# A change to a kernel

A Trainium2 kernel in raw Bass. Each change is traced through the code before it is run; then its result is given, and at the end why.

## The inputs

From the reference program:

~~~python
kernel_name = 'mk_vit_tower_cls_d1_tok_img768_r4_7d6f1a'
~~~

The reference program's inputs, by name, type and shape:

~~~text
x: float32 [16, 3, 96, 96]
cls_tok: float32 [1, 1, 192]
L0_tok_ln_gamma: float32 [3840]
L0_tok_ln_beta: float32 [3840]
L0_tok_W: float32 [3840, 192]
L0_tok_b: float32 [192]
L0_attn_w_q: float32 [192, 192]
L0_attn_b_q: float32 [192]
L0_attn_w_k: float32 [192, 192]
L0_attn_b_k: float32 [192]
L0_attn_w_v: float32 [192, 192]
L0_attn_b_v: float32 [192]
L0_attn_w_o: float32 [192, 192]
L0_attn_b_o: float32 [192]
L0_attn_bias_table: float32 [257, 12]
L0_ffn_router_w: float32 [192, 8]
L0_ffn_w_gate: float32 [8, 192, 192]
L0_ffn_w_up: float32 [8, 192, 192]
L0_ffn_w_down: float32 [8, 192, 192]
L0_ffn_ws_gate: float32 [192, 768]
L0_ffn_ws_up: float32 [192, 768]
L0_ffn_ws_down: float32 [768, 192]
L0_ffn_sg_w: float32 [192, 1]
L0_ffn_sg_b: float32 [1]
~~~

## The kernel

This version passes the check below. Parts that the changes do not touch are left out, as marked.

~~~python
from contextlib import ExitStack
import concourse.bass as bass
from concourse import mybir
F32 = mybir.dt.float32
F16 = mybir.dt.float16
ALU = mybir.AluOpType
ACT = mybir.ActivationFunctionType
AX = mybir.AxisListType
P = 128
IMAGES, POSITIONS, D = 16, 37, 192
N = IMAGES * POSITIONS
HALF = N // 2
TILES = 5
NPAD = TILES * P
# ... lines 15 to 17 left out
INNER, RING, RK = 6, 2, 96
CHUNKS = INNER + RING
# ... lines 20 to 22 left out
BLOCK = GROUPS * POSITIONS
QROWS = 64 + POSITIONS
PAIRS = IMAGES // 2
HV = HD + 1
VW = GROUPS * HV
# ... lines 28 to 30 left out
QC, KC, VC, OC, RC = 0, 384, 768, 960, 1152
AW = RC + 9
QA, KA, QB, KB, VP = 0, 128, 256, 384, 512
RP = VP + RC - VC
PW = RP + 9
CROWS = 97
EXPERTS, HID, SHARED = 8, 192, 768
FT = (SHARED + EXPERTS * HID) // P
ST = SHARED // P
PIECES = 3
# ... lines 41 to 47 stand in the diff
CONSTS = 128 + 2 * CHUNKS + 1 + D + GROUPS + EXPERTS
FRONT = 3 * P
NORMS = ((0, range(0, 5), 5), (10, range(0, 3), 10), (10, range(3, 5), 15), (20, range(0, 3), 20),
         (20, range(3, 5), 25))
def half_block(i):
    return ((0, 0), (1, 0), (0, 1), (1, 1))[i] if i < 4 else divmod(i, 2)
def f_expert(f):
    pair, k = divmod(f - ST, 3)
    return (2 * pair, 2 * pair + 1) if k == 1 else (2 * pair + k // 2, 2 * pair + k // 2)
def kq_product(f):
    half, r = divmod(f, 4)
# ... lines 59 to 61 left out
def vit_kernel(nc, x_inner, x_ring, w_inner, w_ring, gb, consts, j_rev, ind, tok_b, cls, tab,
               aw_a, aw_b, aw_c, f_a, f_b, f_d, gate_rows, out):
    with ExitStack() as ctx:
# ... lines 65 to 68 left out
        PS = ctx.enter_context(nc.psum_tensor("PS", [P, 8, 512], F32))
# ... lines 70 to 85 left out
        jrev = sb("jrev", [QROWS, POSITIONS])
# ... lines 87 to 89 left out
        tabs = sb("tabs", [QROWS, POSITIONS, HEADS])
# ... lines 91 to 101 left out
        jrep = sb("jrep", [QROWS, 6, POSITIONS], F16)
        mkf = sb("mkf", [QROWS, QROWS])
        mksum = sb("mksum", [QROWS, POSITIONS])
        mk = sb("mk", [QROWS, QROWS], F16)
        csum = sb("csum", [P, D])
        small = sb("small", [P, 48, TILES])
        t1 = sb("t1", [P, TILES, D])
        h1 = sb("h1", [P, TILES, D])
        h2 = sb("h2", [P, TILES, D])
        hn = sb("hn", [P, TILES, 256])
        bst = sb("bst", [P, TILES, 6])
        mv = sb("mv", [P, TILES, 2])
# ... lines 114 to 117 left out
        CA, CC = wef[:, 0:NPAD], wef[0:CROWS, NPAD:2 * NPAD]
# ... lines 119 to 135 left out
        PT = xhl[0:BLOCK, 0:PAIRS * LANES * QROWS].rearrange("p (b r q) -> p b r q", b=PAIRS, r=LANES)
        rden = sb("rden", [QROWS, PAIRS // 2, 2 * LANES, GROUPS])
        cn = xs[0:QROWS, 0:PAIRS * 256].rearrange("p (b d) -> p b d", b=PAIRS)
        PC = PT_ * P
        stage = sb("stage", [P, 4 * PC + PT_ * D])
        piece0 = sb("piece0", [P, 3 * PC + PT_ * D])
        def stages(p):
            r = (stage, stage, xhl)[p]
            ab = r[:, 0:4 * PC].rearrange("p (k g c) -> p k g c", k=2, g=2)
            return ab[:, 0], ab[:, 1], r[:, 4 * PC:4 * PC + PT_ * D].rearrange("p (f d) -> p f d", f=PT_)
        def split(p):
            r = (piece0, slab, xsq)[p]
            up = r[:, 0:3 * PC].bitcast(F16).rearrange("p (k g c) -> p k g c", k=3, g=2)
            dn = r[:, 3 * PC:3 * PC + PT_ * D].bitcast(F16).rearrange("p (k f d) -> p k f d", k=2, f=PT_)
            return up[:, 0], up[:, 1], up[:, 2], dn[:, 0], dn[:, 1]
        Gb = xs[:, 0:EXPERTS * N].rearrange("p (e n) -> p e n", e=EXPERTS)
        g8 = whl[:, 0:480].rearrange("p (k t e) -> p k t e", k=12, t=TILES)
        lg = whl[:, 480:525].rearrange("p (t e) -> p t e", t=TILES)
        Gf = whl[:, 525:565].rearrange("p (t e) -> p t e", t=TILES)
# ... lines 155 to 171 left out
        names = """p_sq p_st p_bw p_main p_bias p_t p_k p_q p_v p_s p_pt p_av p_ct p_wo p_r p_gt p_gu p_dn p_end
                   a_first a_xh a_xsq a_s0 a_ring a_bw a_sqr a_cs a_aw a_wh a_sqrt a_hi a_k a_q a_v a_exp a_pth a_chi a_dup a_sig a_gt
                   a_fw a_pre a_silu a_ah
                   v_one v_ind v_pad v_aw0 v_jm v_jr v_xl v_fold v_wl v_awl v_mk v_stat v_h v_hn v_lo  v_kb v_sg v_max v_sub
                   v_cn v_rd v_lg v_dif v_gate v_gx v_fw v_hf v_acc v_fin v_al v_bn
                   g_one g_vz g_v1 g_rows g_fw g_sg g_al""".split()
        S = {n: sem(n) for n in names}
        def bank(b, rows=P):
# ... lines 180 to 207 left out
        def pair_cols(C, p, rows):
            c0 = 2 * p * POSITIONS
            return C[0:rows, c0:c0 + 2 * POSITIONS].rearrange("p (b q) -> p b q", b=2)
        def context_bank(i):
            return (6, 4, 5, 7)[i]
        def pair_queries(b, pr, k, rows):
            c0 = (2 * pr + k) * QROWS
            return PS[0:rows, b, c0:c0 + 2 * 64].rearrange("p (b q) -> p b q", b=2)[:, :, 0:POSITIONS]
        block = ctx.enter_context(nc.Block())
        @block.sync
        def _(sp):
# ... lines 219 to 239 left out
                sp.dma_start(v_rows[h * HALF:h * HALF + VFULL, :].rearrange("(t p) c -> p t c", p=VTILE),
                             vsrc[:, 3 * h:3 * h + 2].rearrange("p t g r c -> p t (g r c)")).then_inc(d_vw[h], 16)
                sp.wait_ge(S["a_v"], 3 * h + 3)
                sp.dma_start(v_rows[h * HALF + VFULL:(h + 1) * HALF, :],
                             vsrc[0:HALF - VFULL, 3 * h + 2].rearrange("p g r c -> p (g r c)")).then_inc(d_vw[h], 16)
            def values_in(h):
                sp.wait_ge(d_vw[h], 32)
                if h == 0:
# ... lines 248 to 254 stand in the diff
                if p == 0:
                    sp.wait_ge(d_aw, 80)
                if p == 1:
                    for h in range(2):
                        values_out(h)
                        values_in(h)
                    sp.wait_ge(S["p_av"], PAIRS)
                    sp.wait_ge(S["a_fw"], 6)
                    sp.wait_ge(S["a_pre"], 3)
                    sp.wait_ge(S["v_fw"], 3)
                    sp.wait_ge(S["g_fw"], 3)
# ... lines 266 to 269 left out
                sp.dma_start(sd, f_d[:, p * PT_:(p + 1) * PT_, :]).then_inc(d_f[p], 16)
# ... lines 271 to 279 left out
            sp.wait_ge(S["v_fin"], TILES)
# ... lines 281 to 283 left out
        def _(pe):
            mm = nc.tensor.matmul
            def beta_rows(i):
# ... lines 287 to 293 left out
                for n, (j, K, w) in enumerate(parts, 10 * i):
                    q = 32 * (n % 4)
                    last = mm(PS[q:q + 32, 2, 0:D], gbflat[0:K, j + 1:j + 33], w, start=(n < 4), stop=(n >= 28))
                if i == 3:
                    last.then_inc(S["p_bw"], 1)
            def square_rows(i):
# ... lines 300 to 302 left out
                K = P if i < 3 else RK
                for half in (0, 1):
                    for j in (2 * i, 2 * i + 1):
                        q = 32 * (j % 4)
                        last = mm(PS[q:q + 32, 6 + half, 0:HALF], one[0:K, :].to_broadcast([K, 32]),
                                  xsqv[0:K, j, half * HALF:(half + 1) * HALF], start=(j < 4), stop=(j >= 4))
                if i == 3:
                    last.then_inc(S["p_sq"], 1)
            def patches(i):
                if i == 0:
                    pe.wait_ge(S["a_cs"], 1)
                K = P if i < 3 else RK
# ... lines 315 to 318 left out
                for j in (2 * i, 2 * i + 1):
# ... lines 320 to 322 left out
                    for t in range(TILES):
# ... lines 324 to 328 left out
                        last = mm(o[:, 0:D], xh[0:K, j, tok], wl[0:K, j, :], start=False, stop=(j == CHUNKS - 1),
                                  skip_group_check=True)
                if i == 3:
                    last.then_inc(S["p_main"], 1)
# ... lines 333 to 337 left out
            for t in range(TILES):
                last = mm(PS[:, 1, t:t + 1], sqrows[:, t * P:(t + 1) * P], one[:, :], start=(t == 0), stop=True,
                          skip_group_check=True)
            last.then_inc(S["p_st"], 1)
            pe.wait_ge(S["a_bw"], 3)
            pe.wait_ge(d_rows, 80)
            for t in range(TILES):
# ... lines 345 to 347 left out
            def keep_warm(bank, n):
                for _ in range(n):
                    mm(PS[:, bank, :], WAh[:, 0:P], WAh[:, 0:512], start=True, stop=True)
            pe.wait_ge(S["a_aw"], 5)
            for name, count, n in (("v_stat", 5, 8), ("v_h", TILES + 3, 6), ("v_stat", 10, 6), ("v_stat", 11, 4)):
                pe.wait_ge(S[name], count)
                keep_warm(1, n)
            def transposes(n, banks, tiles):
                for t in tiles:
                    pe.wait_ge(S["v_hn"], TILES * n + t + 1)
                    oa = PS[:, banks[0], t * P:(t + 1) * P] if t < 3 else PS[:, banks[2], (t - 3) * P:(t - 2) * P]
                    ob = PS[:, banks[1], t * P:(t + 1) * P] if t < 3 else PS[:, banks[2], (t - 1) * P:t * P]
                    nc.tensor.transpose(oa, hn[:, t, 0:P], ident)
                    pe.wait_ge(S["a_dup"], TILES * n + t + 1)
                    nc.tensor.transpose(ob, hn[:, t, P:2 * P], ident).then_inc(S["p_t"], 1)
            transposes(0, (1, 2, 0), range(3))
            keep_warm(7, 3)
# ... lines 365 to 371 left out
            def kq_pass(f, i):
# ... lines 373 to 376 left out
                last = mm(PS[:, kq_bank(f), 0:HALF], wparts(c0, c0 + P)[i],
                          xparts(slice(half * HALF, (half + 1) * HALF))[i], start=(i == 0), stop=(i == 4))
                if i == 4:
                    last.then_inc(S["p_q" if q else "p_k"], 1)
            for passes in ((0, 1), (2,), (3,), (4,)):
                for f in range(4):
                    for i in passes:
# ... lines 384 to 390 left out
            def values(i):
# ... lines 392 to 399 left out
                for k, (w, x) in enumerate(zip(wparts(VP, VP + D), xparts(values_tokens(i)))):
                    last = mm(values_bank(i), x, w, start=(k == 0 and i not in (1, 4)), stop=(k == 4),
                              skip_group_check=True)
                last.then_inc(S["p_v"], 1)
            def scores(u):
                if u >= 1:
                    pe.wait_ge(S["v_sub"], u)
                for r in range(LANES):
                    mm(PS[0:QROWS, 3 + r, 0:SCOLS], mk[:, :], jrep[:, :, :].rearrange("p h k -> p (h k)"),
                       start=True, stop=False, skip_group_check=True)
                for pair in range(2):
                    for bi in (0, 1):
                        b = 2 * (2 * u + pair) + bi
                        tok = slice(b * POSITIONS, (b + 1) * POSITIONS)
                        for g in range(GROUPS):
                            for r in range(LANES):
                                rows = slice(32 * r, 32 * r + 32)
                                col = pair * BLOCK + g * POSITIONS
                                last = mm(PS[64 * bi:64 * bi + POSITIONS, 3 + r, col:col + POSITIONS],
                                          Q32[rows, g // 2, tok], K32[rows, g, tok], start=False, stop=True,
                                          skip_group_check=True)
                last.then_inc(S["p_s"], 1)
            def pt(p):
# ... lines 423 to 428 left out
                for r in range(LANES):
                    last = nc.tensor.transpose(PS[0:BLOCK, (7, 0)[p % 2], r * QROWS:(r + 1) * QROWS],
                                               prob[:, u % 2, r, pair * BLOCK:(pair + 1) * BLOCK],
                                               ident[0:QROWS, 0:QROWS])
                last.then_inc(S["p_pt"], 1)
            def av(p):
# ... lines 435 to 440 left out
                for r in range(LANES):
                    for bi in (0, 1):
                        q0, q1 = (0, 64) if bi == 0 else (64, QROWS)
                        c0 = (p % 2) * LANES * VW + r * VW
                        last = mm(PS[q0:q1, 1 + p // 2 % 2, c0:c0 + VW], PT[:, p, r, q0:q1],
                                  vv[:, 2 * p + bi, :, r * HV:(r + 1) * HV],
                                  start=(p % 2 == 0 and r == 0), stop=True, skip_group_check=True)
                last.then_inc(S["p_av"], 1)
            def ct(p):
                pe.wait_ge(S["v_cn"], p + 1)
                pe.wait_ge(S["g_one"], 2)
                if p == 0:
                    pe.wait_ge(S["v_sub"], 4)
                if p == 6:
                    pe.wait_ge(S["a_pth"], PAIRS)
                b = context_bank(p // 2)
                c0 = (p % 2) * 2 * QROWS
                nc.tensor.transpose(PS[:, b, c0:c0 + QROWS], cn[:, p, 0:P], ident[0:QROWS, 0:QROWS])
                nc.tensor.transpose(PS[:, b, c0 + QROWS:c0 + 2 * QROWS], cn[:, p, P:2 * P],
                                    ident[0:QROWS, 0:QROWS]).then_inc(S["p_ct"], 1)
            def wo(t):
                need = min(2 * (t + 1), PAIRS)
                pe.wait_ge(S["a_chi"], need)
                if t == 4:
                    pe.wait_ge(S["g_rows"], 2)
                tok = slice(t * P, (t + 1) * P)
                mm(attention_out(t), CA[:, tok], awst[:, 0, OC:OC + D], start=(t in (0, 2, 3)), stop=False,
                   skip_group_check=True)
                last = mm(attention_out(t), CC[:, tok], awst[0:CROWS, 2, OC:OC + D], start=False, stop=True,
                          skip_group_check=True)
                last.then_inc(S["p_wo"], 1)
# ... lines 472 to 480 left out
            scores(0)
            values(2)
            for f in (4, 5, 6):
                kq_second(f)
            scores(1)
            kq_second(7)
            for t in (3, 4, 5):
# ... lines 488 to 518 stand in the diff
                pe.wait_ge(S["v_lo"], 8)
                for t in range(TILES):
                    tok = slice(t * P, (t + 1) * P)
                    for k, (x, w) in enumerate(zip(yparts(tok, CROWS), wparts(RP, RP + 9))):
                        mm(PS[:, 7, 9 * t:9 * t + 9], x, w, start=(t == 0 and k == 0), stop=False,
                           skip_group_check=True)
# ... lines 525 to 549 stand in the diff
                else:
                    pe.wait_ge(S["a_gt"], 1)
                for t in (range(4) if k == 0 else (4,)):
                    last = nc.tensor.transpose(PS[0:EXPERTS, 7, t % 4 * P:(t % 4 + 1) * P], Gf[:, t, :], ident)
                last.then_inc(S["p_gt"], 1)
            def down(f):
                pe.wait_ge(S["a_ah"], max(2 * f + 2, 4))
                pe.wait_ge(S["g_al"], min(max(2 * f + 2, 4), 2 * FT - 1))
                if f == FT - 1:
# ... lines 559 to 561 left out
                if f == ST:
                    pe.wait_ge(S["v_acc"], TILES)
                Dh, Dl = split(f // PT_)[3:]
                for t in range(TILES):
                    tok = slice(t * P, (t + 1) * P)
                    o = PS[:, t // 2, D * (t % 2):D * (t % 2) + D]
                    for k, (a, w) in enumerate(((ah, Dh), (al, Dh), (ah, Dl))):
                        last = mm(o, a[:, f % ABUF, tok], w[:, f % PT_, :], start=(f in (0, ST) and t % 2 == 0 and k == 0),
                                  stop=(f in (ST - 1, FT - 1) and k == 2), skip_group_check=True)
# ... lines 571 to 584 stand in the diff
                    down(f - 2)
        @block.scalar
        def _(act):
            A = nc.scalar.activation
            def squares(i):
                act.wait_ge(d_x[i], 16)
                K = P if i < 3 else RK
                for j in (2 * i, 2 * i + 1):
                    A(xsqv[0:K, j, 0:N], xsv[0:K, j, :], ACT.Square,
                      scale=cntroot[0:K, j:j + 1]).then_inc(S["a_xsq"], 1)
            def pixels(i):
                act.wait_ge(d_x[i], 16)
                K = P if i < 3 else RK
                A(xh[0:K, 2 * i:2 * i + 2, 0:N], xsv[0:K, 2 * i:2 * i + 2, :], ACT.Copy,
                  scale=SPIX).then_inc(S["a_xh"], 1)
# ... lines 600 to 616 left out
            def first_shift(i):
                act.wait_ge(d_w[i], 16)
                if i < 3:
                    for j in (2 * i, 2 * i + 1):
                        A(we[:, j, :], slabv[:, 0, j, :], ACT.Identity, scale=gbs[:, 0, j:j + 1]).then_inc(S["a_s0"], 1)
                else:
                    for j in range(RING):
                        A(we[0:RK, INNER + j, :], wring[0:RK, j, :], ACT.Identity,
                          scale=gbs[0:RK, 0, 30 + j:31 + j]).then_inc(S["a_ring"], 1)
            def weights_high(i):
                K = P if i < 3 else RK
# ... lines 628 to 631 left out
                A(wh[0:K, 2 * i:2 * i + 2, 0:D], we[0:K, 2 * i:2 * i + 2, :], ACT.Copy, scale=SPW).then_inc(S["a_wh"], 1)
# ... lines 633 to 649 left out
            for k, (W, rows) in enumerate(((WAh, slice(0, P)), (WB, slice(0, P)), (WC, slice(0, CROWS)))):
                for q in (0, 1):
                    for g in (0, 1):
                        A(lane_cols(W[rows, (QA, KA)[q]:(QA, KA)[q] + P], g), head_cols(rows, k, q, g), ACT.Copy,
                          scale=SW).then_inc(S["a_aw"], 1)
                A(third_packed(W[rows, QB:VP]), third_cols(rows, k), ACT.Copy, scale=SW).then_inc(S["a_aw"], 1)
            for k, (W, rows) in enumerate(((WAh, slice(0, P)), (WB, slice(0, P)), (WC, slice(0, CROWS)))):
                A(W[rows, VP:PW], awst[rows, k, VC:AW], ACT.Copy, scale=SW).then_inc(S["a_aw"], 1)
# ... lines 658 to 665 left out
            act.wait_ge(S["p_main"], 1)
            A(csum[:, :], PS[:, 0, 0:D], ACT.Copy).then_inc(S["a_cs"], 1)
            def ffn_high(p, q):
                if q == 0:
                    act.wait_ge(d_f[p], 48)
                Ah, _, Bw, Dh, _ = split(p)
                k, m = divmod(q, 2)
                W, st = (Ah, Bw, Dh)[k], stages(p)[k]
# ... lines 674 to 680 stand in the diff
                A(st[:, part], st[:, part], ACT.Copy, scale=SW).then_inc(S["a_pre"], 1)
            def root(k):
                row, tiles, ready = NORMS[k]
                act.wait_ge(S["v_stat"], ready)
                A(small[:, row + 1, tiles[0]:tiles[-1] + 1], small[:, row, tiles[0]:tiles[-1] + 1],
                  ACT.Sqrt).then_inc(S["a_sqrt"], 1)
            def high_parts(n, banks, part):
                a, b = ((PS[:, banks[0], 0:FRONT], PS[:, banks[1], 0:FRONT]) if part == 0 else
                        (PS[:, banks[2], 0:2 * P], PS[:, banks[2], 2 * P:4 * P]))
                cols = slice(0, FRONT) if part == 0 else slice(FRONT, NPAD)
                act.wait_ge(S["p_t"], TILES * n + (3, 5)[part])
                if n == 1 and part == 0:
                    act.wait_ge(S["p_v"], VTILES)
                A(XAh[:, cols], a, ACT.Copy, scale=SX).then_inc(S["a_hi"], 1)
                A(XB[:, cols], b, ACT.Copy, scale=SX).then_inc(S["a_hi"], 1)
            def copies(n, tiles):
                for t in tiles:
                    act.wait_ge(S["v_hn"], TILES * n + t + 1)
                    A(hn[:, t, D:256], hn[:, t, P:D], ACT.Copy).then_inc(S["a_dup"], 1)
            def kq_high(f):
# ... lines 701 to 705 left out
                if q:
                    A(Q32[:, g, cols], PS[:, kq_bank(f), 0:HALF], ACT.Copy, scale=QKS / XW).then_inc(S["a_q"], 1)
                else:
                    A(K32[:, 0, cols], PS[:, kq_bank(f), 0:HALF], ACT.Copy, scale=keven[:, :])
                    A(K32[:, 1, cols], PS[:, kq_bank(f), 0:HALF], ACT.Copy, scale=kodd[:, :]).then_inc(S["a_k"], 1)
            def values_copy(t):
                act.wait_ge(S["p_v"], (2, 2, 3, 5, 5, 6)[t])
                if t == 0:
                    act.wait_ge(S["g_v1"], 1)
                o = values_bank(t)
                A(vsrc[0:o.shape[0], t, :, :, 0:HD], o.rearrange("p (r g d) -> p g r d", r=LANES, g=GROUPS), ACT.Copy,
                  scale=1.0 / XW).then_inc(S["a_v"], 1)
# ... lines 718 to 726 stand in the diff
            A(small[:, 46, 0:1], one[:, :], ACT.Exp)
            copies(0, (3, 4))
            kq_high(0)
            kq_high(2)
            kq_high(3)
            high_parts(0, (1, 2, 0), 1)
            values_copy(0)
            values_copy(1)
            ffn_high(0, 2)
            values_copy(2)
            kq_high(4)
            def exps(u):
# ... lines 739 to 741 left out
                A(prob[:, u % 2], sdif[:, u % 2], ACT.Exp, scale=1.0 / (4 * QKS)).then_inc(S["a_exp"], 1)
# ... lines 743 to 745 left out
            ffn_high(0, 3)
# ... lines 747 to 749 left out
            ffn_high(0, 4)
            def ctx_high(i):
                act.wait_ge(S["p_ct"], 2 * i + 2)
                for k, (C, rows) in enumerate(((CA, P), (CC, CROWS))):
                    for pr in (0, 1):
                        last = A(pair_cols(C, 2 * i + pr, rows), pair_queries(context_bank(i), pr, k, rows), ACT.Copy)
                last.then_inc(S["a_chi"], 2)
            def weights_copy(p):
# ... lines 758 to 779 stand in the diff
            A(small[:, 46, 0:1], one[:, :], ACT.Silu)
            def alpha_tanh():
                act.wait_ge(S["v_lg"], 1)
                A(small[:, 31, :], lg[:, :, 8], ACT.Tanh, scale=0.5).then_inc(S["a_sig"], 1)
            def gate_tanh():
                act.wait_ge(S["v_dif"], 1)
                A(small[:, 30, :], small[:, 36, :], ACT.Tanh, scale=0.5).then_inc(S["a_sig"], 1)
            def silu_step(i):
                act.wait_ge(S["p_gu"], i + 1)
                if i >= 2:
                    act.wait_ge(S["v_hf"], i - 1)
                A(silu[:, i % 2, :], PS[:, 3 + 2 * (i % 2), 0:HALF], ACT.Silu, scale=1.0 / XW).then_inc(S["a_silu"], 1)
# ... lines 792 to 800 left out
                A(GT[:, c0:c1], PS[0:EXPERTS, 7, 0:c1 - c0], ACT.Copy).then_inc(S["a_gt"], 1)
            silu_step(0)
            copies(1, (3, 4))
            high_parts(1, (0, 1, 2), 1)
            for i in range(2 * FT + 1):
                if 0 <= i - 1 - GATE_STEP < 2:
                    gate_copy(i - 1 - GATE_STEP)
                if 1 <= i < 2 * FT:
# ... lines 809 to 817 stand in the diff
                if i in range(8, 20, 2):
                    ffn_high(2, (i - 8) // 2)
        @block.gpsimd
        def _(pool):
            G = nc.gpsimd
            G.memset(vhl[0:BLOCK, :], 0.0).then_inc(S["g_vz"], 1)
            pool.wait_ge(S["p_bw"], 1)
            pool.wait_ge(S["v_fold"], 3 * 2 * (SHIFTS - 1))
# ... lines 826 to 833 left out
            pool.wait_ge(S["g_one"], 2)
            G.memset(YC[64:P, :], 0.0).then_inc(S["g_rows"], 1)
            pool.wait_ge(S["g_rows"], 1)
            G.memset(CA[:, N:NPAD], 0.0)
            G.memset(CC[:, N:NPAD], 0.0).then_inc(S["g_rows"], 1)
            def ffn_low(q, scaled):
                Ah, Al, _, Dh, Dl = split(0)
                k, m = divmod(q, 2)
# ... lines 842 to 847 stand in the diff
            ffn_low(5, 3)
            def gated(i):
                f, half = divmod(i, 2)
                n = i - 2 * ST
                pool.wait_ge(d_g[f_expert(f)[0]], 16)
                pool.wait_ge(S["a_silu"], i + 1)
                if n >= 2:
                    pool.wait_ge(S["v_hf"], i - 1)
                cols = slice(half * HALF, (half + 1) * HALF)
                G.tensor_tensor(sgate[:, i % 2, :], silu[:, i % 2, :], Gb[:, f_expert(f)[0], cols],
                                ALU.mult).then_inc(S["g_sg"], 1)
# ... lines 859 to 866 left out
            for i in range(2 * FT):
                if 2 * ST <= i < 2 * FT - 2 and not two_experts(i // 2):
# ... lines 869 to 872 left out
        def _(dve):
# ... lines 874 to 887 left out
            def pixels_low(i):
                K = P if i < 3 else RK
                dve.wait_ge(S["a_xh"], i + 1)
                V.scalar_tensor_tensor(out=xl[0:K, 2 * i:2 * i + 2, 0:N], in0=xsv[0:K, 2 * i:2 * i + 2, :], scalar=SPIX,
                                       in1=xh[0:K, 2 * i:2 * i + 2, 0:N], op0=ALU.mult,
                                       op1=ALU.subtract).then_inc(S["v_xl"], 1)
            dve.wait_ge(d_gb, 16)
            def weights_low(i):
                K = P if i < 3 else RK
                dve.wait_ge(S["a_wh"], i + 1)
                V.scalar_tensor_tensor(out=wl[0:K, 2 * i:2 * i + 2, :], in0=we[0:K, 2 * i:2 * i + 2, :], scalar=SPW,
                                       in1=wh[0:K, 2 * i:2 * i + 2, 0:D], op0=ALU.mult,
                                       op1=ALU.subtract).then_inc(S["v_wl"], 1)
            def fold(i):
                dve.wait_ge(d_w[i], 16)
                for s in range(1, SHIFTS):
                    for j in (2 * i, 2 * i + 1):
# ... lines 905 to 908 left out
                        V.scalar_tensor_tensor(out=we[:, j, :], in0=slabv[:, s, j, :],
                                               scalar=gbs[:, 0, s * INNER + j:s * INNER + j + 1], in1=we[:, j, :],
                                               op0=ALU.mult, op1=ALU.add).then_inc(S["v_fold"], 1)
# ... lines 912 to 919 left out
            two = (slice(0, POSITIONS), slice(64, QROWS))
            for r in two:
                V.tensor_reduce(mksum[r, :], tabs[r, :, :], AX.X, ALU.add).then_inc(S["v_jm"], 1)
                V.tensor_scalar(jrep[r, :, :], jrev[r, :].unsqueeze(1).to_broadcast([POSITIONS, 6, POSITIONS]),
                                16.0, None, ALU.mult).then_inc(S["v_jr"], 1)
            dve.wait_ge(S["v_jm"], 3)
            for r in two:
                for c0 in (0, 64):
                    V.tensor_scalar(mkf[r, c0:c0 + POSITIONS], mksum[r, :], 16.0 / HEADS, None,
                                    ALU.mult).then_inc(S["v_jm"], 1)
# ... lines 930 to 935 left out
            V.tensor_scalar(kodd[:, :], kscale, -1.0 / SK, None, ALU.mult).then_inc(S["v_jm"], 1)
            V.tensor_scalar(keven[:, :], kscale, 1.0 / SK, 1.0 / XW, ALU.mult, ALU.add).then_inc(S["v_jm"], 1)
            low_of = ((WAl, WAh, slice(0, P)), (WB, WB, slice(64, P)), (WC, WC, slice(96, CROWS)))
            def queries_keys_low(k):
                W, hi, rows = low_of[k]
                dve.wait_ge(S["a_aw"], 5 * k + 5)
                for q in (0, 1):
                    c0 = (QA, KA)[q]
                    for g in (0, 1):
                        V.scalar_tensor_tensor(out=lane_cols(W[rows, c0:c0 + P], g), in0=head_cols(rows, k, q, g),
                                               scalar=SW, in1=lane_cols(hi[rows, c0:c0 + P], g), op0=ALU.mult,
                                               op1=ALU.subtract).then_inc(S["v_awl"], 1)
                V.scalar_tensor_tensor(out=third_packed(W[rows, QB:VP]), in0=third_cols(rows, k), scalar=SW,
                                       in1=third_packed(hi[rows, QB:VP]), op0=ALU.mult,
                                       op1=ALU.subtract).then_inc(S["v_awl"], 1)
            def values_low(k):
                W, hi, rows = low_of[k]
                dve.wait_ge(S["a_aw"], 16 + k)
                V.scalar_tensor_tensor(out=W[rows, VP:PW], in0=awst[rows, k, VC:AW], scalar=SW, in1=hi[rows, VP:PW],
                                       op0=ALU.mult, op1=ALU.subtract).then_inc(S["v_awl"], 1)
            def ffn_low(p, q):
                Ah, Al, Bw, Dh, Dl = split(p)
# ... lines 958 to 964 stand in the diff
                queries_keys_low(k)
            values_low(0)
            stat = [0]
            def step(instruction):
                instruction.then_inc(S["v_stat"], 1)
                stat[0] += 1
                dve.wait_ge(S["v_stat"], stat[0])
            def rsqrt(k, scale=1.0):
                row, tiles, ready = NORMS[k]
                v, sd, r, a, b, rs, o = (small[:, row + i, tiles[0]:tiles[-1] + 1] for i in (0, 1, 2, 3, 4, 5, 9))
# ... lines 975 to 981 stand in the diff
            nmean, nsq = small[:, 6, :], small[:, 7, :]
            def centred(t):
                V.scalar_tensor_tensor(out=t1[:, t, :], in0=csum[:, :], scalar=small[:, 6, t:t + 1],
                                       in1=PS[:, 3 + t // 2, 256 * (t % 2):256 * (t % 2) + D], op0=ALU.mult,
                                       op1=ALU.add).then_inc(S["v_h"], 1)
            dve.wait_ge(S["p_main"], 1)
            step(V.tensor_scalar(nmean, PS[:, 3:6, :].rearrange("p a (b c) -> p (a b) c", b=2)[:, 0:TILES, D],
                                 -1.0 / PATCH_DIM, None, ALU.mult))
            V.tensor_tensor(nsq, nmean, nmean, ALU.mult).then_inc(S["v_stat"], 1)
# ... lines 991 to 996 left out
            step(V.tensor_scalar(small[:, 8, :], PS[:, 1, 0:TILES], 1.0 / (32 * PATCH_DIM), None,
                                 ALU.mult))
            step(V.scalar_tensor_tensor(out=small[:, 3, :], in0=nsq, scalar=-1.0 / SPIX ** 2, in1=small[:, 8, :],
                                        op0=ALU.mult, op1=ALU.add))
# ... lines 1001 to 1004 left out
            def residual(n, op, tiles):
                src = (h1, h2)[n]
                for t in tiles:
                    op(t).then_inc(S["v_h"], 1)
                for t in tiles:
                    dve.wait_ge(S["v_h"], TILES * (n + 1) + t + 1)
# ... lines 1011 to 1021 left out
            def normed(n, tiles):
                src, row = (h1, h2)[n], 10 * (n + 1)
                for t in tiles:
                    V.tensor_scalar(hn[:, t, 0:D], src[:, t, :], mv[:, t, 0:1], small[:, row + 9, t:t + 1],
                                    ALU.subtract, ALU.mult).then_inc(S["v_hn"], 1)
            def low_parts(n, banks, part):
                a, b = ((PS[:, banks[0], 0:FRONT], PS[0:64, banks[1], 0:FRONT]) if part == 0 else
                        (PS[:, banks[2], 0:2 * P], PS[0:64, banks[2], 2 * P:4 * P]))
                cols = slice(0, FRONT) if part == 0 else slice(FRONT, NPAD)
                for k, (dst, src, hi) in enumerate(((XAl[:, cols], a, XAh[:, cols]),
                                                     ((XC, YC)[n][0:64, cols], b, XB[0:64, cols]))):
                    dve.wait_ge(S["a_hi"], 4 * n + (k + 1 if part == 0 else 4))
                    V.scalar_tensor_tensor(out=dst, in0=src, scalar=SX, in1=hi, op0=ALU.mult,
                                           op1=ALU.subtract).then_inc(S["v_lo"], 1)
            dve.wait_ge(S["v_h"], TILES)
            def add_patches(t):
                dve.wait_ge(S["p_bias"], (2, 2, 4, 4, 5)[t])
                return V.scalar_tensor_tensor(
                    out=h1[:, t, :], in0=t1[:, t, :], scalar=small[:, 9, t:t + 1],
                    in1=PS[:, (6, 6, 7, 7, 2)[t], D * (t % 2):D * (t % 2) + D], op0=ALU.mult, op1=ALU.add)
# ... lines 1042 to 1047 left out
            def keys_third(f):
                _, _, half = kq_product(f)
                dve.wait_ge(S["p_k"], 2 * half + 2)
                V.tensor_scalar(K32[:, 2, half * HALF:(half + 1) * HALF], PS[:, kq_bank(f), 0:HALF], 0.5 / XW, None,
                                ALU.mult).then_inc(S["v_kb"], 1)
            rsqrt(2)
            low_parts(0, (1, 2, 0), 0)
# ... lines 1055 to 1058 left out
            low_parts(0, (1, 2, 0), 1)
            def differences(u):
                dve.wait_ge(S["p_s"], u + 1)
                s = PS[0:QROWS, 3:7, 0:SCOLS].rearrange("p r (h k) -> p r h k", k=POSITIONS)
                V.tensor_reduce(mx[:, u % 2], s, AX.X, ALU.max).then_inc(S["v_max"], 1)
                dve.wait_ge(S["v_max"], u + 1)
                if u >= 2:
                    dve.wait_ge(S["a_exp"], u - 1)
                V.tensor_tensor(sdif[:, u % 2].rearrange("p r (h k) -> p r h k", k=POSITIONS), s,
                                mx[:, u % 2].unsqueeze(3).to_broadcast([QROWS, LANES, 6, POSITIONS]),
                                ALU.subtract).then_inc(S["v_sub"], 1)
            def normalise(i):
                dve.wait_ge(S["p_av"], 2 * i + 2)
                o = PS[0:QROWS, 1 + i % 2, 0:2 * LANES * VW].rearrange("p (r g c) -> p r g c", r=2 * LANES,
                                                                              g=GROUPS)
                V.reciprocal(rden[:, i], o[:, :, :, HD]).then_inc(S["v_rd"], 1)
                dve.wait_ge(S["v_rd"], i + 1)
                V.tensor_tensor(cn[:, 2 * i:2 * i + 2, 0:D].rearrange("p k (r g d) -> p k r g d", r=LANES, g=GROUPS),
                                o[:, :, :, 0:HD].rearrange("p (k r) g d -> p k r g d", k=2),
                                rden[:, i].rearrange("p (k r) g -> p k r g", k=2).unsqueeze(4).to_broadcast(
                                    [QROWS, 2, LANES, GROUPS, HD]), ALU.mult).then_inc(S["v_cn"], 2)
            differences(0)
            keys_third(5)
            ffn_low(0, 2)
# ... lines 1083 to 1092 stand in the diff
                    out=h2[:, t, :], in0=attention_out(t),
                    scalar=1.0, in1=h1[:, t, :], op0=ALU.mult, op1=ALU.add)
            residual(1, add_attention, (0, 1))
            V.memset(ah[:, :, N:NPAD], 0.0)
            V.memset(al[:, :, N:NPAD], 0.0).then_inc(S["v_pad"], 1)
            residual(1, add_attention, (2,))
            variances(3)
            normalise(3)
            rsqrt(3)
            dve.wait_ge(S["p_t"], TILES)
# ... lines 1103 to 1111 stand in the diff
                gate[0] += 1
                dve.wait_ge(S["v_gate"], gate[0])
            def over8(v):
                return v.unsqueeze(2).to_broadcast([P, TILES, 8])
            m1, s1, m2, s2, dif, both = (small[:, i, :] for i in (32, 33, 34, 35, 36, 37))
            l8 = lg[:, :, 0:8]
            rank = cst_rank[:, :].unsqueeze(1).to_broadcast([P, TILES, 8])
            def choose_first():
                dve.wait_ge(S["p_r"], 1)
                V.tensor_scalar(lg[:, :, :], PS[:, 7, 0:9 * TILES].rearrange("p (t e) -> p t e", t=TILES), 1.0 / XW,
                                None, ALU.mult).then_inc(S["v_lg"], 1)
# ... lines 1123 to 1125 left out
                gstep(V.tensor_tensor(g8[:, 3], g8[:, 2], rank, ALU.mult))
                gstep(V.tensor_reduce(s1, g8[:, 3], AX.X, ALU.max))
                gstep(V.tensor_tensor(g8[:, 4], rank, over8(s1), ALU.is_equal))
            def second_largest():
                gstep(V.scalar_tensor_tensor(out=g8[:, 5], in0=g8[:, 4], scalar=-3e38, in1=l8, op0=ALU.mult,
# ... lines 1131 to 1134 left out
            def choose_second():
                gstep(V.tensor_tensor(g8[:, 7], g8[:, 6], rank, ALU.mult))
                gstep(V.tensor_reduce(s2, g8[:, 7], AX.X, ALU.max))
                gstep(V.tensor_tensor(g8[:, 8], rank, over8(s2), ALU.is_equal))
            def gate_split():
                dve.wait_ge(S["a_sig"], 1)
                V.tensor_scalar(small[:, 38, :], small[:, 31, :], 0.5 / (SH * SW), 0.5 / (SH * SW), ALU.mult,
                                ALU.add).then_inc(S["v_gate"], 1)
                gate[0] += 1
                gstep(V.tensor_scalar(both, small[:, 31, :], -0.25, 0.25, ALU.mult, ALU.add))
            def gate_values():
                dve.wait_ge(S["a_sig"], 2)
                gstep(V.tensor_tensor(small[:, 40, :], small[:, 30, :], both, ALU.mult))
# ... lines 1148 to 1150 left out
                V.tensor_tensor(g8[:, 9], g8[:, 4], over8(small[:, 42, :]), ALU.mult).then_inc(S["v_gate"], 1)
                gate[0] += 1
                gstep(V.tensor_tensor(g8[:, 10], g8[:, 8], over8(small[:, 43, :]), ALU.mult))
                V.tensor_tensor(Gf[:, :, :], g8[:, 9], g8[:, 10], ALU.add).then_inc(S["v_gx"], 1)
            def product(i):
# ... lines 1156 to 1158 left out
                if two_experts(f) or f == FT - 1:
# ... lines 1160 to 1163 left out
                    for r0, r1, e in ((0, 64, e0), (64, P, e1)) if e0 != e1 else ((0, P, e0),):
                        last = V.tensor_tensor(sgate[r0:r1, i % 2, :], silu[r0:r1, i % 2, :],
                                               Gb[r0:r1, e, cols], ALU.mult)
                    last.then_inc(S["v_sg"], 1)
                    dve.wait_ge(S["v_sg"], 2 * ((f - ST) // 3 + (f == FT - 1)) + half + 1)
                elif f >= ST:
                    dve.wait_ge(S["g_sg"], 4 * ((f - ST) // 3) + (f - ST) % 3 + half + 1)
                if f >= ST:
                    src = sgate
                if i >= 3:
                    dve.wait_ge(S["g_al"], i - 2)
                V.scalar_tensor_tensor(out=hf[:, i % 3, :], in0=PS[:, 4 + 2 * (i % 2), 0:HALF], scalar=SH / XW,
                                       in1=src[:, i % 2, :], op0=ALU.mult, op1=ALU.mult).then_inc(S["v_hf"], 1)
            product(0)
# ... lines 1178 to 1191 stand in the diff
                if i in (10, 12, 13, 17, 18, 19):
                    ffn_low(2, (10, 12, 13, 17, 18, 19).index(i))
                if i == 2 * ST + 3:
                    dve.wait_ge(S["p_dn"], ST)
                    for t in range(TILES):
                        V.scalar_tensor_tensor(out=acc[:, t, :], in0=PS[:, t // 2, D * (t % 2):D * (t % 2) + D],
                                               scalar=small[:, 38, t:t + 1], in1=h2[:, t, :], op0=ALU.mult,
                                               op1=ALU.add).then_inc(S["v_acc"], 1)
            dve.wait_ge(S["a_ah"], 2 * FT)
            V.tensor_tensor(al[:, (FT - 1) % ABUF, HALF:N], hf[:, (2 * FT - 1) % 3, :],
                            ah[:, (FT - 1) % ABUF, HALF:N], ALU.subtract).then_inc(S["v_al"], 1)
            for t in range(TILES):
                dve.wait_ge(S["p_end"], t // 2 + 1)
                V.scalar_tensor_tensor(out=fin[:, t, 0:D], in0=PS[:, t // 2, D * (t % 2):D * (t % 2) + D],
                                       scalar=1.0 / (SH * SW), in1=acc[:, t, :], op0=ALU.mult,
# ... lines 1207 to 1226 left out
def _layouts(x, cls_tok, L0_tok_ln_gamma, L0_tok_ln_beta, L0_tok_W, L0_tok_b, L0_attn_w_q, L0_attn_b_q, L0_attn_w_k,
# ... lines 1228 to 1236 left out
    for py in range(6):
# ... lines 1238 to 1251 left out
    own = np.repeat(rows[:, None] // POSITIONS == np.arange(GROUPS)[None, :], HD, 1)
    consts = np.concatenate([
        np.eye(P), cnt, np.where(rows % 32 < HD, 0, -SK / XW)[:, None], np.tile(own, (1, LANES)),
        rows[:, None] // POSITIONS == np.arange(GROUPS)[None, :],
# ... lines 1256 to 1271 left out
    first = (np.arange(NPAD) % POSITIONS == 0) & (np.arange(NPAD) < N)
    j = np.arange(POSITIONS)
    mid = (L0_attn_bias_table.shape[0] - 1) // 2
    return {
        "x_inner": _chunks(inner.reshape(768, N), INNER), "x_ring": _chunks(ring.reshape(192, N), RING),
        "w_inner": np.stack([_chunks(v, INNER) for v in wi]), "w_ring": _chunks(wr, RING),
        "gb": gb, "consts": consts, "j_rev": (j[:, None] + j == POSITIONS - 1).astype(f32),
        "ind": np.stack([~first & (np.arange(NPAD) < N), first]).astype(f32),
        "tok_b": L0_tok_b[None, :], "cls": cls_tok.reshape(1, D),
        "tab": L0_attn_bias_table[mid - (POSITIONS - 1) + j[:, None] + j],
        "aw_a": aw[0:P], "aw_b": np.concatenate([aw[P:], aw[P:]], 0), "aw_c": aw_c,
        "f_a": up[0:P], "f_b": np.concatenate([up[P:], up[P:]], 0), "f_d": _chunks(down, FT),
    }
def kernel(**inputs):
# ... lines 1286 to 1298 left out
    return r.results[0]["out_0_dram"].reshape(IMAGES, POSITIONS, D)
~~~

## The check

Each version is built for the chip and then run in the instruction-level simulator with its race detector on. The run must end, and the outputs must be finite and agree with the reference within bounds. A version can fail by a data race, a semaphore race, a deadlock, NaN or inf, wrong values, a read of memory that it has not written, or a refusal by the build. The simulator fills memory that was never written with NaN and refuses most reads of bytes that still belong to an earlier tile. The race detector takes semaphore waits and drains, with what follows from them, as order. Queue order serves between TensorE's matmuls and transposes, except in the row-tile case below; on another engine it does not order a compute instruction's write after an earlier compute instruction's read, whatever the distance. It also counts as data races, when nothing orders them, two engines on one PSUM bank and 32-partition quadrant, reads included; two matmuls from different row tiles of one tiling mode into one bank and quadrant; and two Pool instructions in which different Q7 cores both read or both write the same 16 partitions, the cores being counted from each operand's start partition. A wait on an engine's compute instruction covers its earlier compute instructions. Most reads of SBUF or PSUM bytes last written under another tensor's name are refused, padding included.

## Change 1, to the kernel above

~~~diff
--- before.py
+++ after.py
@@ -41,7 +41,8 @@
 PT_ = FT // PIECES
 SX, SW, SPIX, SPW, SK, SH, QKS = 64.0, 64.0, 16.0, 256.0, 16.0, 16.0, 64.0
 XW = SX * SW
-GATE_STEP = 6
+GATE_STEP = 7
+PIECE0 = (0, 1, 5, 2, 3, 4)
 STEADY = [(k, m) for m in range(2) for k in range(5)]
 FIRST = [(0, 0), (1, 0), (0, 1), (1, 1)] + [(k, m) for k in range(2, 5) for m in range(2)]
 ABUF = 3
@@ -248,7 +249,7 @@
                     sp.wait_ge(S["g_vz"], 1)
                 src = v_rows[h * HALF:(h + 1) * HALF, :].rearrange("(b k) (g c) -> k b g c", k=POSITIONS, g=GROUPS)
                 for g in range(GROUPS):
-                    for k0, k1 in ((0, 36), (36, POSITIONS)):
+                    for k0, k1 in ((0, 32), (32, POSITIONS)):
                         sp.dma_start(vv[g * POSITIONS + k0:g * POSITIONS + k1, 8 * h:8 * h + 8, g, :],
                                      src[k0:k1, :, g, :]).then_inc(d_vr[h], 16)
             for p in range(PIECES):
@@ -488,31 +489,31 @@
                 values(t)
             keys_ready(1)
             scores(2)
-            for p in range(4):
+            for p in (0, 1):
                 pt(p)
-            scores(3)
             for p in (0, 1):
                 av(p)
-            for p in (4, 5):
+            scores(3)
+            for p in range(2, 6):
                 pt(p)
             for p in range(2, 6):
                 av(p)
             for p in range(4):
                 ct(p)
+            wo(0)
+            for p in (4, 5):
+                ct(p)
+            wo(1)
+            wo(2)
             for p in (6, 7):
                 pt(p)
-            for p in (4, 5):
-                ct(p)
-            for t in range(3):
-                wo(t)
             for p in (6, 7):
                 av(p)
             for p in (6, 7):
                 ct(p)
+            transposes(1, (0, 1, 2), range(3))
             wo(3)
             wo(4)
-            transposes(1, (0, 1, 2), range(3))
-            keep_warm(6, 2)
             def router():
                 pe.wait_ge(S["g_rows"], 2)
                 pe.wait_ge(S["a_hi"], 8)
@@ -525,25 +526,26 @@
                     last = mm(PS[:, 7, 9 * t:9 * t + 9], XO[:, :], WC[:, RP:RP + 9], start=False, stop=True,
                               skip_group_check=True)
                 last.then_inc(S["p_r"], 1)
-            def gu(i):
+            def gu(i, passes=STEADY):
                 f, half = half_block(i)
-                if i % (2 * PT_) == 0:
+                if i % (2 * PT_) == 0 and i > 0:
                     pe.wait_ge(S["a_fw"], 6 * (f // PT_) + 6)
                     pe.wait_ge(S["v_fw"], 6 * (f // PT_) + 3)
-                    if f == 0:
-                        pe.wait_ge(S["g_fw"], 3)
-                if i >= 2:
+                if i == 1 and passes[0][0] == 0:
+                    pe.wait_ge(S["v_h"], 3 * TILES)
+                if i >= 2 and passes[0][0] == 0:
                     pe.wait_ge(S["v_hf"], i - 1)
                 cols = slice(half * HALF, (half + 1) * HALF)
                 Ah, Al, Bw, _, _ = split(f // PT_)
                 fc = slice(f % PT_ * P, (f % PT_ + 1) * P)
                 w5 = [(Ah[:, m, fc], Al[:, m, fc], Bw[:, m, fc], Ah[:, m, fc], Bw[:, m, fc]) for m in range(2)]
                 x5 = yparts(cols)
-                for k, m in FIRST if f == 0 else STEADY:
+                for k, m in passes:
                     if f == 0 and m == 0:
                         tokens_ready(1, half, k)
                     last = mm(PS[:, 3 + 2 * (i % 2) + m, 0:HALF], w5[m][k], x5[k], start=(k == 0), stop=(k == 4))
-                last.then_inc(S["p_gu"], 1)
+                if passes[-1][0] == 4:
+                    last.then_inc(S["p_gu"], 1)
             def gates(k):
                 if k == 0:
                     pe.wait_ge(S["v_gx"], 1)
@@ -571,14 +573,20 @@
                     if f == FT - 1 and t in (1, 3):
                         last.then_inc(S["p_end"], 1)
                 last.then_inc(S["p_dn"] if f < FT - 1 else S["p_end"], 1)
+            pe.wait_ge(S["a_fw"], 6)
+            pe.wait_ge(S["v_fw"], 3)
+            pe.wait_ge(S["g_fw"], 3)
+            for passes in (FIRST[:6], FIRST[6:]):
+                for i in (0, 1):
+                    gu(i, passes)
+            transposes(1, (0, 1, 2), (3, 4))
+            keep_warm(7, 2)
             for f in range(FT + 2):
                 for half in range(2):
-                    if f == 1 and half == 0:
-                        transposes(1, (0, 1, 2), (3, 4))
-                        keep_warm(7, 4)
+                    if f == 1 and half == 1:
                         router()
-                    if f < FT:
-                        gu(2 * f + half)
+                    if 0 < f < FT:
+                        gu(2 * f + half, FIRST if f == 1 and half == 0 else STEADY)
                     if 0 <= 2 * f + half - GATE_STEP < 2:
                         gates(2 * f + half - GATE_STEP)
                 if f >= 2:
@@ -674,7 +682,7 @@
                 part = slice(3 * m, 3 * m + 3) if k == 2 else slice(m, m + 1)
                 A(W[:, part], st[:, part], ACT.Copy, scale=SW).then_inc(S["a_fw"], 1)
             def prescaled(q):
-                act.wait_ge(S["a_fw"], q + 1)
+                act.wait_ge(S["a_fw"], PIECE0.index(q) + 1)
                 k, m = divmod(q, 2)
                 st = stages(0)[k]
                 part = slice(3 * m, 3 * m + 3) if k == 2 else slice(m, m + 1)
@@ -718,9 +726,11 @@
             root(0)
             ffn_high(0, 0)
             ffn_high(0, 1)
+            prescaled(0)
             root(1)
-            prescaled(0)
             prescaled(1)
+            ffn_high(0, 5)
+            prescaled(5)
             copies(0, range(3))
             root(2)
             high_parts(0, (1, 2, 0), 0)
@@ -758,22 +768,20 @@
                 act.wait_ge(S["p_pt"], p + 1)
                 A(PT[:, p].rearrange("p r q -> p (r q)"), PS[0:BLOCK, (7, 0)[p % 2], 0:LANES * QROWS],
                   ACT.Copy).then_inc(S["a_pth"], 1)
-            for p in range(4):
+            for p in (0, 1):
                 weights_copy(p)
             exps(2)
-            ffn_high(0, 5)
-            prescaled(5)
-            for p in (4, 5):
+            for p in range(2, 6):
                 weights_copy(p)
             exps(3)
             A(small[:, 46, 0:1], one[:, :], ACT.Sqrt)
             ctx_high(0)
             ctx_high(1)
+            ctx_high(2)
             for p in (6, 7):
                 weights_copy(p)
-            ctx_high(2)
+            root(3)
             ctx_high(3)
-            root(3)
             copies(1, range(3))
             high_parts(1, (0, 1, 2), 0)
             root(4)
@@ -809,9 +817,9 @@
                     silu_step(i)
                 if i >= 1:
                     act_high(i - 1)
-                if i == 2:
+                if i == 3:
                     alpha_tanh()
-                if i == 4:
+                if i == 5:
                     gate_tanh()
                 if 2 <= i < 8:
                     ffn_high(1, i - 2)
@@ -842,6 +850,7 @@
                 W, hi, st = (Al, None, Dl)[k], (Ah, None, Dh)[k], stages(0)[k]
                 part = slice(3 * m, 3 * m + 3) if k == 2 else slice(m, m + 1)
                 pool.wait_ge(S["a_pre"], scaled)
+                pool.wait_ge(S["v_max"], scaled)
                 G.tensor_tensor(W[:, part], st[:, part], hi[:, part], ALU.subtract).then_inc(S["g_fw"], 1)
             ffn_low(0, 1)
             ffn_low(1, 2)
@@ -958,7 +967,7 @@
                 k, m = divmod(q, 2)
                 W, hi, st, r0 = (Al, Bw, Dl)[k], (Ah, Bw, Dh)[k], stages(p)[k], (0, 64, 0)[k]
                 part = slice(3 * m, 3 * m + 3) if k == 2 else slice(m, m + 1)
-                dve.wait_ge(S["a_fw"], 6 * p + q + 1)
+                dve.wait_ge(S["a_fw"], 6 * p + (PIECE0.index(q) if p == 0 else q) + 1)
                 V.scalar_tensor_tensor(out=W[r0:P, part], in0=st[r0:P, part], scalar=SW, in1=hi[r0:P, part],
                                        op0=ALU.mult, op1=ALU.subtract).then_inc(S["v_fw"], 1)
             for k in range(3):
@@ -975,7 +984,10 @@
                 assert stat[0] == ready
                 dve.wait_ge(S["a_sqrt"], k + 1)
                 step(V.reciprocal(r, sd))
-                V.tensor_scalar(rs, r, scale, None, ALU.mult)
+                if scale == 1.0:
+                    rs = r
+                else:
+                    V.tensor_scalar(rs, r, scale, None, ALU.mult)
                 step(V.tensor_tensor(a, r, r, ALU.mult))
                 step(V.scalar_tensor_tensor(out=b, in0=a, scalar=-0.5, in1=v, op0=ALU.mult, op1=ALU.mult))
                 step(V.scalar_tensor_tensor(out=o, in0=b, scalar=1.5, in1=rs, op0=ALU.add, op1=ALU.mult))
@@ -1083,10 +1095,11 @@
             differences(1)
             ffn_low(0, 3)
             differences(2)
+            normalise(0)
             ffn_low(0, 4)
             differences(3)
-            for i in range(3):
-                normalise(i)
+            normalise(1)
+            normalise(2)
             def add_attention(t):
                 dve.wait_ge(S["p_wo"], (2, 2, 3, 5, 5)[t])
                 return V.scalar_tensor_tensor(
@@ -1103,9 +1116,9 @@
             normed(1, range(3))
             residual(1, add_attention, (3, 4))
             variances(4)
-            low_parts(1, (0, 1, 2), 0)
             rsqrt(4)
             normed(1, (3, 4))
+            low_parts(1, (0, 1, 2), 0)
             gate = [0]
             def gstep(instruction):
                 instruction.then_inc(S["v_gate"], 1)
@@ -1178,14 +1191,14 @@
             low_parts(1, (0, 1, 2), 1)
             for i in range(1, 2 * FT):
                 product(i)
-                if i == 1:
+                if i == 2:
                     choose_first()
-                if i == 2:
+                if i == 3:
                     second_largest()
-                if i == 3:
+                if i == 4:
                     choose_second()
                     gate_split()
-                if i == 4:
+                if i == 5:
                     gate_values()
                 if 5 <= i < 11:
                     ffn_low(1, i - 5)
~~~

### Trace

1. The diff, hunk by hunk.
 - GATE_STEP goes 6 to 7; PIECE0 is new.
 - The `values_in` row split goes 36 to 32 (vv, d_vr).
 - PE attention order: pt/av/scores/ct/wo/transposes (banks 0-7; p_pt, p_av, p_ct, p_wo); keep_warm(6,2) is dropped.
 - `gu` gains `passes`; its waits move (banks 3-6, p_gu).
 - PE tail: first two blocks split in two; router moves after gu(2).
 - `prescaled` and DVE `ffn_low` index through PIECE0 (a_fw).
 - ACT: piece 5 early; weights_copy/ctx_high/root(3) reordered; tanh steps one later.
 - Pool `ffn_low` adds a v_max wait.
 - `rsqrt` aliases rs to r when scale is 1.
 - DVE: normalise(0) earlier, low_parts(1, part 0) later, gate steps one later.

2. DMA split. Each (g, half) still issues two DMAs, so d_vr gets 3*2*16 = 96 as before. Rows 0:32 and 32:37 cover 37 exactly, on both sides. Closed.

3. Does the a_fw count match the new piece order? ACT now runs `ffn_high(0, 0)`, 1, 5, 2, 3, 4. PIECE0 = (0,1,5,2,3,4), so index+1 is 1, 2, 3 for prescaled 0, 1, 5, and 4, 5, 6 for DVE pieces 2, 3, 4. a_pre reaches 1, 2, 3 in the order 0, 1, 5, which Pool's `ffn_low(0, 1)`, `(1, 2)`, `(5, 3)` use. prescaled(5) scales only stage part 3:6 of the down weights; DVE piece 4 reads part 0:3. For piece 1, `6 * p + q + 1` stays. d_f[0] was waited at q == 0. The counts agree.

4. Does Pool's `v_max` wait block? v_max gets one increment per differences(u); values 1, 2, 3 come from u = 0, 1, 2. None needs g_fw. The g_rows memsets precede these calls, so wo(4) does not hang on them. Closed.

5. Can the attention order form a cycle? PE: scores(2) (v_sub 2), pt 0,1, av 0,1, scores(3) (v_sub 3). ACT: weights_copy 0,1, exps(2). DVE: differences(2), then normalise(0) at p_av 2. av 1 needs weights_copy(1) and vv, neither of which needs differences(3). Then scores(3) gets v_sub 3 from differences(2), already ahead of normalise(0). Next pt 2..5 need exps(1) and exps(2); exps(2) sits before weights_copy(2). exps(3) needs v_sub 4, and differences(3) needs only scores(3). normalise(1), (2) need av 3 and 5. No cycle.

6. Are banks 1 and 2 safe for an earlier av(0)? It follows weights_copy(0) data; the av waits (435 to 440) are not printed, but an ACT copy of PT must precede the read, and that copy comes after all values_copy in ACT order. av(4) reuses bank 1 (1 + 2 % 2), read by normalise(0), which is now even earlier. prob half 0 is rewritten by exps(2) after weights_copy(1), which waited p_pt 2; half 1 by exps(3) after weights_copy(5). Safe.

7. Second half of attention. ct 0..3 use banks 6 and 4 after v_sub 4. wo(0) needs a_chi 2 from ctx_high(0); ct 4,5 use bank 5; wo(1) needs a_chi 4, wo(2) a_chi 6, and ACT now does ctx_high(2) before weights_copy(6). Then pt 6,7 write banks 7 and 0. Could wo(2) lie in bank 0 and be overwritten? `attention_out` is left out. The start flags (0, 2, 3) group tiles {0,1}, {2}, {3,4}, and the new `v_h` wait before gu(1), banks 5 and 6, fits a last group there. Nothing printed shows a conflict.

8. ACT root(3) before ctx_high(3): root(3) needs v_stat 20 from variances(3), which needs wo 0..2 only. ct 6,7 need normalise(3), and DVE does it after variances(3) without needing a_sqrt. So ctx_high(3) follows. transposes(1, range(3)) need v_hn 6..8 and a_dup; both follow root(3). They write banks 0 and 1: bank 0's last reader weights_copy(7) precedes root(3), and bank 1's reader normalise(2) precedes it on DVE. wo(3) afterwards needs a_chi 8; residual (3,4) waits p_wo 5 after normed(1, range(3)). No cycle.

9. The split gu. FIRST[:6] is (0,0),(1,0),(0,1),(1,1),(2,0),(2,1); FIRST[6:] is (3,0),(3,1),(4,0),(4,1). gu(0) uses banks 3 and 4, gu(1) banks 5 and 6, so the four open groups are in separate banks and each start, at k == 0, clears only its own; the Trainium skill's PSUM page limits the clear to the bank. half_block gives (0,0) and (1,0): both read half 0, tokens below 296, within tiles 0..2. gu(0)'s tokens_ready for k 0..2, then 3..4, comes ahead of gu(1)'s same passes. p_gu is incremented only when passes end at k = 4: i = 0 gives 1, i = 1 gives 2. gu(1) waits v_h 15, so all add_attention reads are done. The piece 0 waits a_fw 6, v_fw 3, g_fw 3 now stand before the loop.

10. Does moving low_parts(1, part 0) after rsqrt(4) hang? rsqrt(4) needs root(4), which ACT runs after high_parts part 0 at p_t 8; that comes from transposes range(3). wo 3,4 follow those transposes. Then v_lo 6 releases gu(0)'s later passes, silu_step(0), copies(1, (3,4)), and transposes (3,4), placed after gu(0) on PE. Moving on freely.

11. Router and gates. Order is gu(2), router, gu(3). Router needs v_lo 8: low_parts part 1 follows product(0). choose_first after product(2) needs p_r 1; product(2) needs gu(2). ACT i = 3 runs silu_step(3) (p_gu 4, v_hf 2), act_high(2), then alpha_tanh on v_lg. DVE i = 4 gate_split needs a_sig 1. gate_tanh at i = 5 follows silu_step(5), and gate_values follows product(5). gates(0) comes after gu(7) at f = 3, half 1 (v_gx from DVE i = 5); gate_copy(0) at ACT i = 8, before silu_step(8); gates(1) after gu(8), which needs v_hf 7 only. Last block: gu(35) uses STEADY, with p_gu 36.

12. rs = r: r is written once under a step wait and only read later. No step was removed, so `assert stat[0] == ready` holds.

13. Weighing. Every new wait has a matching earlier increment, and the banks that move are released first. The riskiest access is gu(1) opening banks 5 and 6 before the last tokens are finished; `pe.wait_ge(S["v_h"], 3 * TILES)` closes it. The unprinted attention_out banks leave some doubt. The forecast is a pass.

Verdict before the run: it passes the check (chance of passing: 83 in 100).

### Result

The version passed the check. It also gave the right result on a Trainium2 chip.

## Why change 1 passed

A near version failed with a data race:

~~~text
PsumBankConflict: PSUM bank conflict (core 0): DVE READ(PS) and the earlier PE WRITE(PS) both use PSUM bank 5, partitions 0-31, and nothing orders them: the earlier instruction is PE instruction #648 and engine DVE is only synchronized with PE instructions through #637.
Prior Instruction I-927 :  PE Matmult out=[dt.float32@PS_set+2560:[[4096, 128], [1, 296]]] in=[dt.float16@XB_set:[[640, 128], [1, 296]], dt.float16@piece0_set+3200:[[6912, 128], [1, 128]]] start_tensor_calc=False stop_tensor_calc=False tile_size=(128, 128) tile_position=(0, 0) 
[cut]
~~~

From that version to this one:

~~~diff
--- before.py
+++ after.py
@@ -532,4 +532,6 @@
                     pe.wait_ge(S["a_fw"], 6 * (f // PT_) + 6)
                     pe.wait_ge(S["v_fw"], 6 * (f // PT_) + 3)
+                if i == 1 and passes[0][0] == 0:
+                    pe.wait_ge(S["v_h"], 3 * TILES)
                 if i >= 2 and passes[0][0] == 0:
                     pe.wait_ge(S["v_hf"], i - 1)
~~~

The weakest place is the split of the first blocks. Under `for passes in (FIRST[:6], FIRST[6:]):`, gu(1)'s first six passes now follow gu(0)'s first six, before gu(0)'s k 3 and 4. Unsplit, gu(1) began only after all of gu(0), whose last passes likely waited on the low parts (the `tokens_ready` body is left out). In the DVE code those come after `residual(1, add_attention, (3, 4))`, so that wait also covered the residual reads.

Here `pe.wait_ge(S["v_h"], 3 * TILES)` replaces it: v_h reaches 15 only when all five add_attention calls are done. wo(4) stands earlier on PE, so the wait can be met.

The near version lacks just that wait and the `if` above it. Its message names a PE write at PS+2560, which is 5 × 512, bank 5. The piece0 offset 3200 is 4 × 768 + 128, the Bw slice of f = 1, m = 0; with start and stop both False this is gu(1), k = 2. The DVE read in bank 5 is likely add_attention of tile 3 or 4, since `attention_out` is not printed. The rule, from the check and the PSUM page of the Trainium skill, is that two engines on one bank and quadrant need an order, reads included.

The trace in hindsight. The forecast was right. Steps 9 and 13 decided it: step 9 has gu(1) on banks 5 and 6 and waiting for v_h 15, and step 13 names that access as the riskiest and the v_h line as its guard, which the near version confirms. One clause is false: step 5 says that differences(3) needs only scores(3), but under `if u >= 2:` it also waits for a_exp 2. This does no harm, since exps(1) needs nothing from scores(3). Step 6 rested on the left-out waits of `av`, and step 7 on the left-out `attention_out`, for which it inferred banks 5 and 6 from the new wait. The message makes bank 5 likely for a late tile, and the pass settles both doubts for the checker; the chip run gave the right result too.

To carry over. When a block of matmuls is split so that some passes start before a wait that used to precede them, check which other engine's reads of the destination PSUM banks that wait also covered, and find the line that now orders them.
